# A change to a kernel

A Trainium2 kernel in raw Bass. Each change is traced through the code before it is run; then its result is given, and at the end why.

## The inputs

From the reference program:

~~~python
kernel_name = 'mk_gnn_resnorm_d4_gnn_r8_ad32a9'
~~~

The reference program's inputs, by name, type and shape:

~~~text
x: float32 [6250, 256]
src: int32 [100000]
dst: int32 [100000]
edge_type_8: int32 [100000]
L0_gnn_weight: float32 [8, 256, 256]
L0_gnn_h_bias: float32 [256]
L0_gnn_loop_weight: float32 [256, 256]
L1_gnn_W_l: float32 [256, 256]
L1_gnn_b_l: float32 [256]
L1_gnn_W_r: float32 [256, 256]
L1_gnn_gamma: float32 [256]
L1_gnn_beta: float32 [256]
L2_gnn_W0: float32 [256, 256]
L2_gnn_al0: float32 [4, 64]
L2_gnn_ar0: float32 [4, 64]
L2_gnn_W1: float32 [256, 256]
L2_gnn_al1: float32 [4, 64]
L2_gnn_ar1: float32 [4, 64]
L2_gnn_W2: float32 [256, 256]
L2_gnn_al2: float32 [4, 64]
L2_gnn_ar2: float32 [4, 64]
L3_gnn_W: float32 [256, 256]
~~~

## The kernel

This version passes the check below. Parts that the changes do not touch are left out, as marked.

~~~python
import concourse.bass as bass
from concourse import mybir
from contextlib import ExitStack
FP = mybir.dt.float32
BF = mybir.dt.bfloat16
I32 = mybir.dt.int32
ALU = mybir.AluOpType
ACT = mybir.ActivationFunctionType
AX = mybir.AxisListType
P = 128
N = 6250
E = 100000
D = 256
H = 4
DH = D // H
# ... lines 16 to 22 stand in the diff
CH = -(-T // P)
RING = 32
UG = 16
GV = 3
GRING = GV * UG
S = -(-(T + NB - 1) // RING) * RING
KG = S // UG
assert KG % GV == 1
SC = -(-(S + UG) // P)
SP_ = SC * P
RT = SC * P
NODST = 7000
NF = 5
BIG = 3.0e38
W4 = D + H
LN_EPS = 1e-5
# ... lines 39 to 44 stand in the diff
    def __init__(self, eng, sem, at=0):
        self.eng, self.sem, self.at, self.n = eng, sem, at, 0
    def done(self, ins):
        self.n += 1
        ins.then_inc(self.sem, 1)
    def met(self):
        self.eng.wait_ge(self.sem, self.at + self.n)
    def link(self, ins):
        self.done(ins)
        self.met()
def wait_apart(eng, sem, value, passed):
    eng.wait_ge(sem, value)
    eng.sem_inc(passed, 1)
def build(nc, x, src, dst, etype, w_rel, h_bias, w_loop, w_l, b_l, w_r, gamma, beta,
# ... lines 59 to 61 left out
    def sb(name, shape, dt, c=None):
        return (c or ctx).enter_context(nc.sbuf_tensor(name, shape, dt))
    def sem(name):
        if name not in sems:
            sems[name] = nc.alloc_semaphore(name=name)
        return sems[name]
    tiles_gathered = nc.alloc_semaphore(name="tiles_gathered")
    waits_met = nc.alloc_semaphore(name="waits_met")
    def clear_sems():
        numbers = sorted(s.num for s in sems.values())
        with nc.Block() as block:
            @block.gpsimd
            def _(pool):
                while numbers:
                    lo = hi = numbers.pop(0)
                    while numbers and numbers[0] == hi + 1:
                        hi = numbers.pop(0)
                    pool.sem_clear(range(lo, hi + 1))
        for s in sems.values():
# ... lines 81 to 87 stand in the diff
    cont = sb("cont", [1, SP_ // UG], FP)
    block_of = sb("block_of", [1, S], I32)
    places = sb("places", [1, NBA, 2], I32)
    valid = sb("valid", [P, NBA], FP)
    deg = sb("deg", [P, NBA], FP)
    rdeg = sb("rdeg", [P, NBA], FP)
    dinv = sb("dinv", [P, NBA], FP)
    ident = sb("ident", [P, P], FP)
    iota_f = sb("iota_f", [P, P], FP)
    iota_p = sb("iota_p", [P, 1], FP)
    ones = sb("ones", [P, P], FP)
    eps = sb("eps", [P, 1], FP)
    ps = [ctx.enter_context(nc.psum_tensor(f"ps{i}", [P, 512], FP)) for i in range(8)]
    table0 = nc.dram_tensor("table0", (R * NP, D), FP, kind="Internal").ap()
    tables = [nc.dram_tensor(f"table{i}", (NB * P, W4 if i in (2, 3, 4) else D), FP, kind="Internal").ap()
              for i in range(1, 6)]
    tiles_dram = nc.dram_tensor("tiles_dram", (RT, NF * P), FP, kind="Internal").ap()
    dloc_dram = nc.dram_tensor("dloc_dram", (SP_, P), BF, kind="Internal").ap()
# ... lines 106 to 123 stand in the diff
                nc.gpsimd.memset(dst_i[:, full, :], NODST)
                nc.gpsimd.memset(prev_i[:, full, :], NODST)
# ... lines 126 to 219 stand in the diff
                               allow_small_or_imprecise_dtypes=True)
# ... lines 221 to 241 stand in the diff
                by_inner = lambda a: a[:].unsqueeze(1).to_broadcast([P, NB, NB])
                ch.link(nc.vector.scalar_tensor_tensor(out=key[:], in0=num[:], scalar=64.0, in1=ids[:], op0=ALU.mult,
                                                       op1=ALU.add))
                ch.link(nc.vector.tensor_tensor(less[:], by_inner(key), key[:].unsqueeze(2).to_broadcast([P, NB, NB]),
                                                ALU.is_lt))
# ... lines 247 to 265 left out
                                        step[:].unsqueeze(2).to_broadcast([P, SC, NB]), ALU.is_le)
                ch.link(nc.vector.tensor_tensor(ind0[:], cum0[:].unsqueeze(1).to_broadcast([P, SC, NB]),
                                                step[:].unsqueeze(2).to_broadcast([P, SC, NB]), ALU.is_le))
                nc.vector.tensor_reduce(blk[:], ind[:], op=ALU.add, axis=AX.X)
                ch.link(nc.vector.tensor_tensor(ind0[:], ind0[:], ind[:], ALU.subtract))
# ... lines 271 to 367 stand in the diff
                           places[0:1, bass.ds(i, 1), what:what + 1].rearrange("a o w -> a (o w)"), min_val=0, max_val=top)
        return nc.s_assert_within(r, 0, top, skip_runtime_bounds_check_because=why_place)
    iters = S // RING
    slot_full = [nc.alloc_semaphore(name=f"slot_full{j}") for j in range(GRING)]
    used = [0] * GRING
    def gather_rows(pool, rows, width, table, stage, staged, step_done, u, ring, full):
        nbuf = ring // u
        def batch(i, v):
            pool.wait_ge(staged[v], i * 16 + 16)
            for j in range(v * u, (v + 1) * u):
                wait_apart(pool, step_done, i * ring + (j + 1), waits_met)
                nc.gpsimd.indirect_dma_start(
                    out=rows[:, j, 0:width], out_offset=None, in_=table,
                    in_offset=bass.IndirectOffsetOnAxis(ap=stage[:, j:j + 1], axis=0),
                ).then_inc(full[j], 16)
# ... lines 383 to 396 left out
    def aggregate(name, table, index, with_deg, after, clear):
# ... lines 398 to 403 left out
        hot_ready, step_done, added, counted = (sem(f"{q}_{name}") for q in ("hot", "step", "added", "counted"))
# ... lines 405 to 409 left out
        after.added, after.banks = added, banks
        with nc.Block() as block:
            @block.gpsimd
            def _(pool):
                if with_deg:
                    nc.gpsimd.memset(rows[:, :, D:D + 1], 1.0).then_inc(ones_set, 1)
                pool.sem_inc(step_done, RING)
                gather_rows(pool, rows, D, table, stage, staged, step_done, u8, RING, slot_full)
# ... lines 418 to 472 left out
            def _(act):
                after.act_first(act)
                for i in range(NB):
                    after.act(act, i)
                after.act_last(act)
# ... lines 478 to 497 left out
    def load(name, pairs):
        s = sem(f"load_{name}")
        with nc.Block() as block:
            @block.sync
            def _(sp):
                for out_, in_ in pairs:
# ... lines 504 to 663 stand in the diff
            self.ob_out = [sem(f"ob_out_a0{u}") for u in range(2)]
            self.w = sb("w_a0", [P, 3, 2, D], FP, c)
            self.bias = sb("bias0", [P, D], FP, c)
            self.bl = sb("bl", [P, D], FP, c)
# ... lines 668 to 682 left out
        def load_x(self, act, i):
            u = i % 2
            act.dma_start(self.xi[0:LAST, u, :], x[bass.ds(place_of(act, i, 0, (NB - 1) * P), LAST), :]).then_inc(self.x_in[u], 16)
            act.dma_start(self.xi[LAST:P, u, :], x[bass.ds(place_of(act, i, 1, N - P + LAST), P - LAST), :]).then_inc(self.x_in[u], 16)
        def act_first(self, act):
            for n, a in enumerate((w_loop, w_l, w_r)):
                act.dma_start(self.w[:, n], w_view(a)).then_inc(self.weights, 16)
            act.dma_start(self.bias[:], h_bias.partition_broadcast(P)).then_inc(self.weights, 16)
            act.dma_start(self.bl[:], b_l.partition_broadcast(P)).then_inc(self.weights, 16)
# ... lines 692 to 694 left out
        def act_x(self, act, i):
            act.wait_ge(self.x_turned, i + 1)
            nc.scalar.copy(self.xt[:, 0].rearrange("p h e -> p (h e)"), ps[4][:, 0:2 * P]).then_inc(self.xt_x, 1)
        def act(self, act, i):
            u = i % 2
            act.wait_ge(self.spread, i + 1)
            nc.scalar.activation(self.root[:], self.mv[:, 1:2], ACT.Sqrt, bias=eps[:]).then_inc(self.rooted, 1)
# ... lines 702 to 755 left out
        def turn_x(self, pe, i):
            pe.wait_ge(self.x_in[i % 2], 32 * (i // 2 + 1))
            if i:
                pe.wait_ge(self.xt_c, i)
            nc.tensor.transpose(ps[4][:, 0:P], self.xi[:, i % 2, 0:P], ident[:])
            nc.tensor.transpose(ps[4][:, P:2 * P], self.xi[:, i % 2, P:D], ident[:]).then_inc(self.x_turned, 1)
        def times(self, pe, n, half_of, bank):
            for h in range(2):
                mm = nc.tensor.matmul(bank[:, 0:D], self.xt[:, half_of, h, :], self.w[:, n, h, :], start=h == 0, stop=h == 1)
# ... lines 765 to 810 left out
            def _(act):
                act.wait_ge(s, 2)
                nc.scalar.sqrt(root[:], deg[:]).then_inc(r, 1)
# ... lines 814 to 890 left out
            def _(sp):
                sp.dma_start(gam[:], gamma.partition_broadcast(P)).then_inc(loaded, 16)
                sp.dma_start(bet[:], beta.partition_broadcast(P)).then_inc(loaded, 16)
# ... lines 894 to 909 left out
            def _(act):
                act.wait_ge(s, 4)
                nc.scalar.activation(var[:], var[:], ACT.Sqrt, bias=eps[:]).then_inc(r, 1)
# ... lines 913 to 927 left out
            def _(dve):
                ch = Chain(dve, s)
                for q in range(2):
                    ch.link(nc.vector.tensor_tensor(t[:], w[:, :, 0:D], av[:, q:q + 1, :].to_broadcast([P, 2, D]), ALU.mult))
                    for k in range(2):
                        ch.link(nc.vector.tensor_reduce(w[:, k, D + q * H:D + (q + 1) * H], heads(t[:, k, :]),
                                                        op=ALU.add, axis=AX.X))
        return w
    def first_gat_table(c, gam, bet, w):
        ob = sb("obg0", [P, B, W4], FP, c)
# ... lines 938 to 943 left out
        xt = sb("xt_g0", [P, B, 2, P], FP, c)
# ... lines 945 to 948 left out
        stored = [sem(f"stored_g0{u}") for u in range(B)]
# ... lines 950 to 952 left out
            def _(pool):
                nc.gpsimd.memset(er_all[:, NB:NBA, :], 0.0).then_inc(cleared, 1)
# ... lines 955 to 1052 left out
    LAG = 4
# ... lines 1054 to 1140 left out
            def copy_xt(self, act, i):
                act.wait_ge(self.turned, i + 1)
                if i:
                    act.wait_ge(self.mm_done, i)
                nc.scalar.activation(self.xt[:].rearrange("p h e -> p (h e)"), slot_bank[:, 0:2 * P],
                                     ACT.Relu).then_inc(self.xt_ready, 1)
# ... lines 1147 to 1276 left out
        def copy_xt(self, act, j, bank):
            act.wait_ge(self.turned, j + 1)
            if j >= 2:
                act.wait_ge(self.mm_done, j - 1)
            nc.scalar.copy(self.xt[:, j % 2].rearrange("p h e -> p (h e)"), bank[:, 0:2 * P]).then_inc(self.xt_ready, 1)
# ... lines 1282 to 1295 left out
        def store(self, sp, j):
            to = tables[4][bass.ds(place_of(sp, j, 0, (NB - 1) * P), P), :]
            sp.lower_ap_dma(to)
            sp.wait_ge(self.taken, j + 1)
            sp.dma_start(to, self.ob[:, j % OUTS]).then_inc(self.stored[j % OUTS], 16)
# ... lines 1301 to 1304 left out
        rest = tuple(range(NB - 1 - LAG, NB))
# ... lines 1306 to 1338 left out
    def aggregate_gat(name, table, beside, of_kind):
# ... lines 1340 to 1345 left out
        whole = sb(f"whole_{name}", [1, GV, 2, H, UG + 2], FP, c)
# ... lines 1347 to 1371 left out
        base, full = list(used), slot_full
# ... lines 1373 to 1377 left out
        after = of_kind(c, added, banks, moved)
        R4 = UG * H
        count = ps[7][:, 0:P]
        turned = ps[4]
# ... lines 1382 to 1395 left out
        with nc.Block() as block:
            @block.gpsimd
            def _(pool):
                pool.sem_inc(step_done, GRING)
                gather_rows(pool, rows, W4, table, stage, staged, step_done, UG, GRING, full)
# ... lines 1401 to 1428 left out
            def _(dve):
# ... lines 1430 to 1559 left out
                for k in range(KG):
# ... lines 1561 to 1596 left out
                    for j in range(13, 16):
                        accumulate(k, j, acc[j - 12])
                        if j == 14 and n:
                            first = accs(n, 0)
# ... lines 1601 to 1728 left out
    class AfterA5:
# ... lines 1730 to 1740 left out
        def act(self, act, i):
            u = i % 2
            act.wait_ge(self.spread, i + 1)
            nc.scalar.activation(self.root[:], self.mv[:, 1:2], ACT.Sqrt, bias=eps[:]).then_inc(self.rooted, 1)
            act.wait_ge(self.normed, i + 1)
            act.dma_start(out[bass.ds(place_of(act, i, 1, N - P + LAST), P - LAST), :],
                          self.ob[LAST:P, u]).then_inc(self.tail_out, 16)
            act.wait_ge(self.tail_out, 16 * (i + 1))
            act.dma_start(out[bass.ds(place_of(act, i, 0, (NB - 1) * P), LAST), :],
                          self.ob[0:LAST, u]).then_inc(self.out[u], 16)
# ... lines 1751 to 1753 left out
        def dve(self, dve, i, at):
# ... lines 1755 to 1768 left out
            elif at == 6:
# ... lines 1770 to 1772 left out
                nc.vector.tensor_scalar(self.ob[:, i % 2], here, self.mv[:, 0:1], self.rstd[:], ALU.subtract,
                                        ALU.mult).then_inc(self.normed, 1)
        def pe_first(self, pe):
            pass
# ... lines 1777 to 1805 stand in the diff
    c_row0.close()
    clear_sems()
    degrees()
    c = ExitStack()
    aggregate("a1", tables[0], rows_src, False, AfterA1(c), False)
    c.close()
    clear_sems()
# ... lines 1813 to 1815 left out
def kernel(x, src, dst, edge_type_8, L0_gnn_weight, L0_gnn_h_bias, L0_gnn_loop_weight, L1_gnn_W_l, L1_gnn_b_l,
# ... lines 1817 to 1824 left out
    def given(name, a):
        a = np.ascontiguousarray(a)
        arrays[name] = a
        return nc.dram_tensor(name, a.shape, mb.dt.from_np(a.dtype), kind="ExternalInput").ap()
# ... lines 1829 to 1840 left out
~~~

## The check

Each version is built for the chip and then run in the instruction-level simulator with its race detector on. The run must end, and the outputs must be finite and agree with the reference within bounds. A version can fail by a data race, a semaphore race, a deadlock, NaN or inf, wrong values, a read of memory that it has not written, or a refusal by the build. The simulator fills memory that was never written with NaN and refuses most reads of bytes that still belong to an earlier tile.

## Change 1, to the kernel above

~~~diff
--- before.py
+++ after.py
@@ -16,7 +16,7 @@
 R = 8
 NB = -(-N // P)
 NBA = NB + 1
-NP = NBA * P
+NP = NB * P
 LAST = N - (NB - 1) * P
 T = -(-E // P)
 TAIL = E - (T - 1) * P
@@ -39,6 +39,7 @@
 BN_EPS = 1e-5
 L2_EPS = 1e-12
 HALF = 0.5 ** 0.5
+COUNT_AT, TURNS_AT, ROWS_AFTER, WHOLE_AFTER = 4, 14, 15, 24
 def done_by(i):
     return -(-(i + 1) * (T + NB - 1) // NB)
 class Chain:
@@ -81,7 +82,6 @@
             nc.release_semaphore(s)
         sems.clear()
     cur = sb("cur", [P, NBA, D], FP)
-    agg = sb("agg", [P, NBA, W4], FP)
     rows_src = sb("rows_src", [P, SP_], I32)
     dloc = sb("dloc", [P, SP_], FP)
     mneg = sb("mneg", [P, SP_], FP)
@@ -106,18 +106,51 @@
     marks_dram = nc.dram_tensor("marks_dram", (SP_ * H, 2 * P), BF, kind="Internal").ap()
     whole_dram = nc.dram_tensor("whole_dram", (2, SP_), FP, kind="Internal").ap()
     x2_dram = nc.dram_tensor("x2_dram", (NBA * P, D), FP, kind="Internal").ap()
-    def raw_edges(c):
+    def steps_and_first_table():
+        c = ExitStack()
+        w0 = sb("w0", [P, 2, R * D], FP, c)
+        ob = sb("ob0", [P, 4, R * D], FP, c)
+        xt = sb("xt0", [P, 2, 2, P], FP, c)
         f = sb("fields", [P, SC, NF, P], FP, c)
-        c2 = ExitStack()
-        dst_i = sb("dst_i", [P, SC, P], I32, c2)
-        prev_i = sb("prev_i", [P, SC, P], I32, c2)
-        next_i = sb("next_i", [P, SC, P], I32, c2)
-        src_i = sb("src_i", [P, SC, P], I32, c2)
-        typ_i = sb("typ_i", [P, SC, P], I32, c2)
-        m, ld, st, ch_sem = sem("raw_memset"), sem("raw_loaded"), sem("raw_stored"), sem("raw_chain")
+        dst_i, prev_i, next_i, src_i, typ_i = (sb(f"{q}_i", [P, SC, P], I32, c) for q in ("dst", "prev", "next", "src", "typ"))
+        thr, first, num, zero, cum, cum0, shift, ids, key, rank = (sb(q, [P, NB], FP, c) for q in (
+            "thr", "first", "num", "zero", "cum", "cum0", "shift", "ids", "key", "rank"))
+        cnt = sb("cnt", [P, 2 * NB], FP, c)
+        step, blk, til, blk128, id_of = (sb(q, [P, SC], FP, c) for q in ("step", "blk", "til", "blk128", "id_of"))
+        til_i = sb("til_i", [P, SC], I32, c)
+        ind = sb("ind", [P, SC, NB], FP, c)
+        ind0 = sb("ind0", [P, SC, NB], FP, c)
+        brow = sb("brow", [1, SP_], FP, c)
+        crow = sb("crow", [1, SP_], FP, c)
+        wrow = sb("wrow", [1, 2, SP_], FP, c)
+        ordered = sb("ordered", [P, NBA], FP, c)
+        place_f = sb("place_f", [1, NBA, 2], FP, c)
+        cmp_lo = sb("cmp_lo", [P, NB, CH], FP, c)
+        cmp_hi = sb("cmp_hi", [P, NB, CH], FP, c)
+        less = sb("less", [P, NB, NB], FP, c)
+        at_rank = sb("at_rank", [P, NB, NB], FP, c)
+        d16 = sb("d16", [P, SC, P], BF, c)
+        as_rows = lambda a: a[:].rearrange("p a b -> p (a b)")[:, 0:SC * P].rearrange("p (c e) -> p c e", e=P)
+        ok, mrow = as_rows(at_rank), as_rows(less)
+        marks16 = sb("marks16", [P, SC, 2, P], BF, c)
+        whole = sb("whole", [P, 2, SC], FP, c)
+        (cleared, constants, made, numbered, edges_in, fields_made, tiles_stored, counted, summed, tiles_ready, masked, rows_out,
+         turned_in, copied, packed, whole_out) = (sem(f"{q}_s") for q in (
+             "cleared", "constants", "made", "numbered", "edges_in", "fields_made", "tiles_stored", "counted", "summed",
+             "tiles_ready", "masked", "rows_out", "turned_in", "copied", "packed", "whole_out"))
+        w_in, x_turned, xt_ready, mm_done, taken = (sem(f"{q}_l0") for q in ("w_in", "x_turned", "xt", "mm", "taken"))
+        groups = (0, 4, 12, NB)
+        x_in = [sem(f"x_in_l0{q}") for q in range(3)]
+        stored = [sem(f"stored_l0{u}") for u in range(4)]
+        gth = tiles_gathered
         full = CH - 1
         rest = T - 1 - full * P
         e0 = full * P * P
+        assert SC == CH
+        t0 = table0.rearrange("(r n) d -> n r d", r=R)
+        def load_x(eng, q):
+            lo, hi = groups[q], min(groups[q + 1], NB - 1)
+            eng.dma_start(cur[:, lo:hi, :], x[lo * P:hi * P, :].rearrange("(b p) d -> p b d", p=P)).then_inc(x_in[q], 16)
         with nc.Block() as block:
             @block.gpsimd
             def _(pool):
@@ -126,94 +159,18 @@
                 nc.gpsimd.memset(prev_i[0:1, 0, 0:1], -1)
                 nc.gpsimd.memset(next_i[:, full, :], NODST)
                 nc.gpsimd.memset(src_i[:, full, :], 0)
-                nc.gpsimd.memset(typ_i[:, full, :], 0)
+                nc.gpsimd.memset(typ_i[:, full, :], 0).then_inc(cleared, 1)
                 nc.gpsimd.memset(ident[:], 0.0)
+                nc.gpsimd.memset(cur[:, NB - 1:NBA, :], 0.0)
                 nc.gpsimd.memset(ones[:], 1.0)
-                nc.gpsimd.memset(eps[:], LN_EPS).then_inc(m, 1)
-                pool.wait_ge(m, 1)
+                nc.gpsimd.memset(eps[:], LN_EPS).then_inc(constants, 1)
+                pool.wait_ge(constants, 1)
                 nc.gpsimd.affine_select(out=ident[:], in_=ident[:], compare_op=ALU.not_equal, fill=1.0,
                                         base=0, pattern=[[-1, P]], channel_multiplier=1)
                 nc.gpsimd.iota(iota_f[:], [[1, P]], base=0, channel_multiplier=0,
                                allow_small_or_imprecise_dtypes=True)
                 nc.gpsimd.iota(iota_p[:], [[0, 1]], base=0, channel_multiplier=1,
-                               allow_small_or_imprecise_dtypes=True)
-            @block.sync
-            def _(sp):
-                sp.wait_ge(m, 1)
-                n = 0
-                for tile, a in ((dst_i, dst), (src_i, src), (typ_i, etype)):
-                    sp.dma_start(tile[:, 0:full, :], a[0:e0].rearrange("(c p e) -> p c e", p=P, e=P)).then_inc(ld, 16)
-                    sp.dma_start(tile[0:rest, full, :], a[e0:e0 + rest * P].rearrange("(p e) -> p e", e=P)).then_inc(ld, 16)
-                    sp.dma_start(tile[rest:rest + 1, full, 0:TAIL],
-                                 a[E - TAIL:E].rearrange("(p e) -> p e", p=1)).then_inc(ld, 16)
-                    n += 48
-                sp.dma_start(prev_i[:, 1:full, :], dst[P * P - 1:e0 - 1].rearrange("(c p e) -> p c e", p=P, e=P)).then_inc(ld, 16)
-                sp.dma_start(prev_i[1:P, 0, :], dst[P - 1:P * P - 1].rearrange("(p e) -> p e", e=P)).then_inc(ld, 16)
-                sp.dma_start(prev_i[0:1, 0, 1:P], dst[0:P - 1].rearrange("(p e) -> p e", p=1)).then_inc(ld, 16)
-                sp.dma_start(prev_i[0:rest, full, :], dst[e0 - 1:e0 - 1 + rest * P].rearrange("(p e) -> p e", e=P)).then_inc(ld, 16)
-                sp.dma_start(prev_i[rest:rest + 1, full, 0:TAIL],
-                             dst[E - TAIL - 1:E - 1].rearrange("(p e) -> p e", p=1)).then_inc(ld, 16)
-                sp.dma_start(next_i[:, 0:full, :], dst[1:e0 + 1].rearrange("(c p e) -> p c e", p=P, e=P)).then_inc(ld, 16)
-                sp.dma_start(next_i[0:rest, full, :], dst[e0 + 1:e0 + 1 + rest * P].rearrange("(p e) -> p e", e=P)).then_inc(ld, 16)
-                sp.dma_start(next_i[rest:rest + 1, full, 0:TAIL - 1],
-                             dst[E - TAIL + 1:E].rearrange("(p e) -> p e", p=1)).then_inc(ld, 16)
-                n += 16 * 8
-                sp.wait_ge(ld, n)
-        assert SC == CH
-        with nc.Block() as block:
-            @block.vector
-            def _(dve):
-                ch = Chain(dve, ch_sem)
-                nc.vector.tensor_copy(f[:, :, 0, :], dst_i[:])
-                nc.vector.tensor_copy(f[:, :, 1, :], src_i[:])
-                ch.link(nc.vector.tensor_copy(f[:, :, 2, :], typ_i[:]))
-                ch.link(nc.vector.scalar_tensor_tensor(out=f[:, :, 2, :], in0=f[:, :, 2, :], scalar=float(NP),
-                                                       in1=f[:, :, 1, :], op0=ALU.mult, op1=ALU.add))
-                nc.vector.tensor_tensor(f[:, :, 3, :], dst_i[:], prev_i[:], ALU.not_equal)
-                ch.link(nc.vector.tensor_tensor(f[:, :, 4, :], dst_i[:], next_i[:], ALU.not_equal))
-        with nc.Block() as block:
-            @block.sync
-            def _(sp):
-                sp.dma_start(tiles_dram.rearrange("(c p) w -> p c w", p=P),
-                             f[:].rearrange("p c f e -> p c (f e)")).then_inc(st, 16)
-                sp.wait_ge(st, 16)
-        c2.close()
-        return f
-    def make_steps(c, f):
-        thr = sb("thr", [P, NB], FP, c)
-        cnt = sb("cnt", [P, 2 * NB], FP, c)
-        first = sb("first", [P, NB], FP, c)
-        num = sb("num", [P, NB], FP, c)
-        zero = sb("zero", [P, NB], FP, c)
-        cum = sb("cum", [P, NB], FP, c)
-        cum0 = sb("cum0", [P, NB], FP, c)
-        shift = sb("shift", [P, NB], FP, c)
-        step = sb("step", [P, SC], FP, c)
-        ind = sb("ind", [P, SC, NB], FP, c)
-        ind0 = sb("ind0", [P, SC, NB], FP, c)
-        blk = sb("blk", [P, SC], FP, c)
-        til = sb("til", [P, SC], FP, c)
-        til_i = sb("til_i", [P, SC], I32, c)
-        blk128 = sb("blk128", [P, SC], FP, c)
-        brow = sb("brow", [1, SP_], FP, c)
-        crow = sb("crow", [1, SP_], FP, c)
-        wrow = sb("wrow", [1, 2, SP_], FP, c)
-        ids = sb("ids", [P, NB], FP, c)
-        key = sb("key", [P, NB], FP, c)
-        rank = sb("rank", [P, NB], FP, c)
-        ordered = sb("ordered", [P, NBA], FP, c)
-        place_f = sb("place_f", [1, NBA, 2], FP, c)
-        id_of = sb("id_of", [P, SC], FP, c)
-        c2 = ExitStack()
-        cmp_lo = sb("cmp_lo", [P, NB, CH], FP, c2)
-        cmp_hi = sb("cmp_hi", [P, NB, CH], FP, c2)
-        less = sb("less", [P, NB, NB], FP, c2)
-        at_rank = sb("at_rank", [P, NB, NB], FP, c2)
-        a_s, b_s, g_s, t_s = sem("steps_thr"), sem("steps_cmp"), sem("steps_sum"), sem("steps_tiles")
-        ch_sem = sem("steps_chain")
-        with nc.Block() as block:
-            @block.gpsimd
-            def _(pool):
+                               allow_small_or_imprecise_dtypes=True).then_inc(made, 1)
                 nc.gpsimd.iota(thr[:], [[P, NB]], base=0, channel_multiplier=0,
                                allow_small_or_imprecise_dtypes=True)
                 nc.gpsimd.iota(step[:], [[P, SC]], base=0, channel_multiplier=1,
@@ -221,21 +178,76 @@
                 nc.gpsimd.iota(ids[:], [[1, NB]], base=0, channel_multiplier=0,
                                allow_small_or_imprecise_dtypes=True)
                 nc.gpsimd.memset(ordered[:], float(NB))
-                nc.gpsimd.memset(zero[:], 0.0).then_inc(a_s, 1)
+                nc.gpsimd.memset(zero[:], 0.0).then_inc(numbered, 1)
+                pool.wait_ge(tiles_ready, 1)
+                pool.wait_ge(tiles_stored, 16)
+                for k in range(SC):
+                    nc.gpsimd.indirect_dma_start(
+                        out=f[:, k, :, :].rearrange("p f e -> p (f e)"), out_offset=None, in_=tiles_dram,
+                        in_offset=bass.IndirectOffsetOnAxis(ap=til_i[:, k:k + 1], axis=0)).then_inc(gth, 16)
+            @block.sync
+            def _(sp):
+                sp.wait_ge(cleared, 1)
+                for tile, a in ((dst_i, dst), (src_i, src), (typ_i, etype)):
+                    sp.dma_start(tile[:, 0:full, :], a[0:e0].rearrange("(c p e) -> p c e", p=P, e=P)).then_inc(edges_in, 16)
+                    sp.dma_start(tile[0:rest, full, :], a[e0:e0 + rest * P].rearrange("(p e) -> p e", e=P)).then_inc(edges_in, 16)
+                    sp.dma_start(tile[rest:rest + 1, full, 0:TAIL],
+                                 a[E - TAIL:E].rearrange("(p e) -> p e", p=1)).then_inc(edges_in, 16)
+                sp.dma_start(prev_i[:, 1:full, :], dst[P * P - 1:e0 - 1].rearrange("(c p e) -> p c e", p=P, e=P)).then_inc(edges_in, 16)
+                sp.dma_start(prev_i[1:P, 0, :], dst[P - 1:P * P - 1].rearrange("(p e) -> p e", e=P)).then_inc(edges_in, 16)
+                sp.dma_start(prev_i[0:1, 0, 1:P], dst[0:P - 1].rearrange("(p e) -> p e", p=1)).then_inc(edges_in, 16)
+                sp.dma_start(prev_i[0:rest, full, :], dst[e0 - 1:e0 - 1 + rest * P].rearrange("(p e) -> p e", e=P)).then_inc(edges_in, 16)
+                sp.dma_start(prev_i[rest:rest + 1, full, 0:TAIL],
+                             dst[E - TAIL - 1:E - 1].rearrange("(p e) -> p e", p=1)).then_inc(edges_in, 16)
+                sp.dma_start(next_i[:, 0:full, :], dst[1:e0 + 1].rearrange("(c p e) -> p c e", p=P, e=P)).then_inc(edges_in, 16)
+                sp.dma_start(next_i[0:rest, full, :], dst[e0 + 1:e0 + 1 + rest * P].rearrange("(p e) -> p e", e=P)).then_inc(edges_in, 16)
+                sp.dma_start(next_i[rest:rest + 1, full, 0:TAIL - 1],
+                             dst[E - TAIL + 1:E].rearrange("(p e) -> p e", p=1)).then_inc(edges_in, 16)
+                load_x(sp, 1)
+                sp.wait_ge(fields_made, 3)
+                sp.dma_start(tiles_dram.rearrange("(c p) w -> p c w", p=P),
+                             f[:].rearrange("p c f e -> p c (f e)")).then_inc(tiles_stored, 16)
+                load_x(sp, 2)
+                sp.wait_ge(constants, 1)
+                sp.dma_start(cur[0:LAST, NB - 1, :], x[(NB - 1) * P:N, :]).then_inc(x_in[2], 16)
+                for i in range(NB):
+                    sp.wait_ge(taken, 4 * i + 4)
+                    sp.dma_start(t0[i * P:(i + 1) * P, :, :], ob[:, i % 4].rearrange("p (r d) -> p r d", r=R)).then_inc(stored[i % 4], 16)
+                    if i == ROWS_AFTER:
+                        sp.wait_ge(masked, 1)
+                        sp.dma_start(dloc_dram.rearrange("(c p) e -> p c e", p=P), d16[:]).then_inc(rows_out, 16)
+                        by_step = marks_dram.rearrange("(c p h) e -> h p c e", p=P, h=H)
+                        for h in range(H):
+                            sp.dma_start(by_step[h], marks16[:].rearrange("p c q e -> p c (q e)")).then_inc(rows_out, 16)
+                    if i == WHOLE_AFTER:
+                        sp.wait_ge(packed, 1)
+                        sp.dma_start(whole_dram.rearrange("(o q) e -> o q e", o=1), wrow[:]).then_inc(whole_out, 16)
+                for u in range(4):
+                    sp.wait_ge(stored[u], 16 * -(-(NB - u) // 4))
+                sp.wait_ge(rows_out, 16 * (1 + H))
+                sp.wait_ge(whole_out, 16)
             @block.vector
             def _(dve):
-                ch = Chain(dve, ch_sem)
-                dve.wait_ge(a_s, 1)
+                ch = Chain(dve, fields_made)
+                dve.wait_ge(edges_in, 16 * 17)
+                nc.vector.tensor_copy(f[:, :, 0, :], dst_i[:])
+                nc.vector.tensor_copy(f[:, :, 1, :], src_i[:])
+                ch.link(nc.vector.tensor_copy(f[:, :, 2, :], typ_i[:]))
+                ch.done(nc.vector.scalar_tensor_tensor(out=f[:, :, 2, :], in0=f[:, :, 2, :], scalar=float(NP),
+                                                       in1=f[:, :, 1, :], op0=ALU.mult, op1=ALU.add))
+                nc.vector.tensor_tensor(f[:, :, 3, :], dst_i[:], prev_i[:], ALU.not_equal)
+                ch.done(nc.vector.tensor_tensor(f[:, :, 4, :], dst_i[:], next_i[:], ALU.not_equal))
+                ch = Chain(dve, sem("steps_chain"))
+                dve.wait_ge(numbered, 1)
                 nc.vector.tensor_tensor(cmp_hi[:], f[:, 0:CH, 0, P - 1:P].rearrange("p c o -> p o c").to_broadcast([P, NB, CH]),
                                         thr[:].unsqueeze(2).to_broadcast([P, NB, CH]), ALU.is_lt)
                 ch.link(nc.vector.tensor_scalar(num[:], thr[:], float(P), None, ALU.add))
                 ch.link(nc.vector.tensor_tensor(cmp_lo[:], f[:, 0:CH, 0, 0:1].rearrange("p c o -> p o c").to_broadcast([P, NB, CH]),
                                                 num[:].unsqueeze(2).to_broadcast([P, NB, CH]), ALU.is_lt))
                 nc.vector.tensor_reduce(cnt[:, 0:NB], cmp_hi[:], op=ALU.add, axis=AX.X)
-                ch.link(nc.vector.tensor_reduce(cnt[:, NB:2 * NB], cmp_lo[:], op=ALU.add, axis=AX.X))
-                nc.vector.tensor_copy(first[:], zero[:]).then_inc(b_s, 1)
-                dve.wait_ge(g_s, 1)
-                ch.link(nc.vector.tensor_copy(cnt[:], ps[0][:, 0:2 * NB]))
+                nc.vector.tensor_reduce(cnt[:, NB:2 * NB], cmp_lo[:], op=ALU.add, axis=AX.X).then_inc(counted, 1)
+                dve.wait_ge(summed, 1)
+                ch.link(nc.vector.tensor_copy(cnt[:], ps[6][:, 0:2 * NB]))
                 ch.link(nc.vector.tensor_copy(first[:], cnt[:, 0:NB]))
                 ch.link(nc.vector.tensor_tensor(num[:], cnt[:, NB:2 * NB], first[:], ALU.subtract))
                 ch.link(nc.vector.tensor_scalar(num[:], num[:], 1.0, None, ALU.max))
@@ -271,97 +283,106 @@
                 ch.link(nc.vector.tensor_tensor(ind[:], ind0[:], shift[:].unsqueeze(1).to_broadcast([P, SC, NB]), ALU.mult))
                 ch.link(nc.vector.tensor_reduce(til[:], ind[:], op=ALU.add, axis=AX.X))
                 ch.link(nc.vector.tensor_tensor(til[:], til[:], step[:], ALU.add))
+                nc.vector.tensor_copy(til_i[:], til[:]).then_inc(tiles_ready, 1)
                 ch.link(nc.vector.tensor_tensor(ind0[:], ind0[:], ordered[:, 0:NB].unsqueeze(1).to_broadcast([P, SC, NB]),
                                                 ALU.mult))
                 ch.link(nc.vector.tensor_reduce(id_of[:], ind0[:], op=ALU.add, axis=AX.X))
-                nc.vector.tensor_scalar(blk128[:], id_of[:], float(P), None, ALU.mult)
-                nc.vector.tensor_copy(til_i[:], til[:]).then_inc(t_s, 1)
+                ch.link(nc.vector.tensor_scalar(blk128[:], id_of[:], float(P), None, ALU.mult))
+                ch = Chain(dve, sem("rows_chain"))
+                dve.wait_ge(gth, 16 * SC)
+                d = f[:, :, 0, :]
+                ch.link(nc.vector.tensor_tensor(d, d, blk128[:].unsqueeze(2).to_broadcast([P, SC, P]), ALU.subtract))
+                ch.link(nc.vector.tensor_scalar(ok, d, 0.0, None, ALU.is_ge))
+                ch.link(nc.vector.scalar_tensor_tensor(out=ok, in0=d, scalar=float(P), in1=ok,
+                                                       op0=ALU.is_lt, op1=ALU.mult))
+                ch.link(nc.vector.scalar_tensor_tensor(out=d, in0=d, scalar=1.0, in1=ok, op0=ALU.add, op1=ALU.mult))
+                ch.link(nc.vector.tensor_scalar(d, d, -1.0, None, ALU.add))
+                nc.vector.tensor_copy(d16[:], d)
+                nc.vector.tensor_scalar(mrow, ok, BIG, -BIG, ALU.mult, ALU.add)
+                ch.link(nc.vector.tensor_tensor(f[:, :, 3, :], f[:, :, 3, :], ok, ALU.mult))
+                nc.vector.tensor_tensor(f[:, :, 4, :], f[:, :, 4, :], ok, ALU.mult)
+                ch.link(nc.vector.tensor_tensor(ok, ok, f[:, :, 3, :], ALU.subtract))
+                nc.vector.tensor_scalar(marks16[:, :, 0, :], f[:, :, 3, :], -BIG, None, ALU.mult)
+                nc.vector.tensor_scalar(marks16[:, :, 1, :], f[:, :, 4, :], -BIG, None, ALU.mult)
+                nc.vector.tensor_reduce(whole[:, 0, :], f[:, :, 3, :], op=ALU.max, axis=AX.X)
+                ch.link(nc.vector.tensor_reduce(whole[:, 1, :], f[:, :, 4, :], op=ALU.max, axis=AX.X))
+                nc.vector.tensor_scalar(whole[:], whole[:], -BIG, None, ALU.mult).then_inc(masked, 1)
+                for k in range(SC):
+                    col = slice(k * P, (k + 1) * P)
+                    dve.wait_ge(turned_in, k + 1)
+                    nc.vector.tensor_copy(dloc[:, col], ps[6][:, 0:P])
+                    nc.vector.tensor_copy(mneg[:, col], ps[6][:, P:2 * P])
+                    nc.vector.tensor_copy(rows_src[:, col], ps[6][:, 2 * P:3 * P])
+                    nc.vector.tensor_copy(row0[:, col], ps[6][:, 3 * P:4 * P])
+                    nc.vector.tensor_copy(crow[:, col], ps[7][0:1, 0:P])
+                    nc.vector.tensor_copy(wrow[:, :, col], ps[7][0:1, P:3 * P].rearrange("o (q e) -> o q e", q=2))
+                    nc.vector.tensor_copy(brow[:, col], ps[7][0:1, 3 * P:4 * P]).then_inc(copied, 1)
+                dve.wait_ge(copied, SC)
+                nc.vector.tensor_copy(cont[:], crow[:].rearrange("o (k u) -> o u k", u=UG)[:, 0])
+                nc.vector.tensor_copy(block_of[:], brow[:, 0:S]).then_inc(packed, 1)
+            @block.scalar
+            def _(act):
+                load_x(act, 0)
+                for r in range(R):
+                    act.dma_start(w0[:, :, r * D:(r + 1) * D], w_view(w_rel[r])).then_inc(w_in, 16)
+                def copy_xt(i):
+                    act.wait_ge(x_turned, i + 1)
+                    nc.scalar.copy(xt[:, i % 2].rearrange("p h e -> p (h e)"), ps[4 + i % 2][:, 0:2 * P]).then_inc(xt_ready, 1)
+                copy_xt(0)
+                for i in range(NB):
+                    for n in range(4):
+                        act.wait_ge(mm_done, 4 * i + n + 1)
+                        if n == 0 and i >= 4:
+                            act.wait_ge(stored[i % 4], 16 * (i // 4))
+                        nc.scalar.copy(ob[:, i % 4, n * 512:(n + 1) * 512], ps[n][:, 0:512]).then_inc(taken, 1)
+                        if n == 0 and i + 1 < NB:
+                            copy_xt(i + 1)
             @block.tensor
             def _(pe):
-                pe.wait_ge(b_s, 1)
-                nc.tensor.matmul(ps[0][:, 0:2 * NB], ones[:], cnt[:], start=True, stop=True).then_inc(g_s, 1)
-        c2.close()
-        sf = f
-        ok = sb("ok", [P, SC, P], FP, c)
-        d16 = sb("d16", [P, SC, P], BF, c)
-        mrow = sb("mrow", [P, SC, P], FP, c)
-        marks16 = sb("marks16", [P, SC, 2, P], BF, c)
-        whole = sb("whole", [P, 2, SC], FP, c)
-        gth, cal, st = tiles_gathered, sem("steps_rows"), sem("steps_stored")
-        with nc.Block() as block:
-            @block.gpsimd
-            def _(pool):
-                for k in range(SC):
-                    nc.gpsimd.indirect_dma_start(
-                        out=sf[:, k, :, :].rearrange("p f e -> p (f e)"), out_offset=None, in_=tiles_dram,
-                        in_offset=bass.IndirectOffsetOnAxis(ap=til_i[:, k:k + 1], axis=0)).then_inc(gth, 16)
-                pool.wait_ge(gth, 16 * SC)
-        ch2 = sem("rows_chain")
-        with nc.Block() as block:
-            @block.vector
-            def _(dve):
-                ch = Chain(dve, ch2)
-                d = sf[:, :, 0, :]
-                ch.link(nc.vector.tensor_tensor(d, d, blk128[:].unsqueeze(2).to_broadcast([P, SC, P]), ALU.subtract))
-                ch.link(nc.vector.tensor_scalar(ok[:], d, 0.0, None, ALU.is_ge))
-                ch.link(nc.vector.scalar_tensor_tensor(out=ok[:], in0=d, scalar=float(P), in1=ok[:],
-                                                       op0=ALU.is_lt, op1=ALU.mult))
-                ch.link(nc.vector.scalar_tensor_tensor(out=d, in0=d, scalar=1.0, in1=ok[:], op0=ALU.add, op1=ALU.mult))
-                ch.link(nc.vector.tensor_scalar(d, d, -1.0, None, ALU.add))
-                nc.vector.tensor_copy(d16[:], d)
-                nc.vector.tensor_scalar(mrow[:], ok[:], BIG, -BIG, ALU.mult, ALU.add)
-                ch.link(nc.vector.tensor_tensor(sf[:, :, 3, :], sf[:, :, 3, :], ok[:], ALU.mult))
-                nc.vector.tensor_tensor(sf[:, :, 4, :], sf[:, :, 4, :], ok[:], ALU.mult)
-                ch.link(nc.vector.tensor_tensor(ok[:], ok[:], sf[:, :, 3, :], ALU.subtract))
-                nc.vector.tensor_scalar(marks16[:, :, 0, :], sf[:, :, 3, :], -BIG, None, ALU.mult)
-                nc.vector.tensor_scalar(marks16[:, :, 1, :], sf[:, :, 4, :], -BIG, None, ALU.mult)
-                nc.vector.tensor_reduce(whole[:, 0, :], sf[:, :, 3, :], op=ALU.max, axis=AX.X)
-                ch.link(nc.vector.tensor_reduce(whole[:, 1, :], sf[:, :, 4, :], op=ALU.max, axis=AX.X))
-                nc.vector.tensor_scalar(whole[:], whole[:], -BIG, None, ALU.mult).then_inc(cal, 1)
-            @block.sync
-            def _(sp):
-                sp.wait_ge(cal, 1)
-                sp.dma_start(dloc_dram.rearrange("(c p) e -> p c e", p=P), d16[:]).then_inc(st, 16)
-                by_step = marks_dram.rearrange("(c p h) e -> h p c e", p=P, h=H)
-                for h in range(H):
-                    sp.dma_start(by_step[h], marks16[:].rearrange("p c q e -> p c (q e)")).then_inc(st, 16)
-                sp.wait_ge(st, 16 * (1 + H))
-        tr, cp = sem("turned"), sem("turned_copied")
-        with nc.Block() as block:
-            @block.tensor
-            def _(pe):
-                for k in range(SC):
+                def turn_x(i):
+                    for q in range(3):
+                        if i == groups[q]:
+                            pe.wait_ge(x_in[q], 32 if q == 2 else 16)
+                    if i >= 2:
+                        pe.wait_ge(xt_ready, i - 1)
+                    to = ps[4 + i % 2]
+                    nc.tensor.transpose(to[:, 0:P], cur[:, i, 0:P], ident[:])
+                    nc.tensor.transpose(to[:, P:2 * P], cur[:, i, P:D], ident[:]).then_inc(x_turned, 1)
+                def count_steps():
+                    pe.wait_ge(counted, 1)
+                    nc.tensor.matmul(ps[6][:, 0:2 * NB], ones[:], cnt[:], start=True, stop=True).then_inc(summed, 1)
+                def turn_steps(k):
                     if k:
-                        pe.wait_ge(cp, 2 * k)
-                    for j, a in enumerate((sf[:, k, 0, :], mrow[:, k, :], sf[:, k, 1, :], sf[:, k, 2, :])):
-                        nc.tensor.transpose(ps[j][:, 0:P], a, ident[:]).then_inc(tr, 1)
-                    nc.tensor.transpose(ps[4][:, 0:P], ok[:, k, :], ident[:])
+                        pe.wait_ge(copied, k)
+                    else:
+                        pe.wait_ge(masked, 1)
+                    for j, a in enumerate((f[:, k, 0, :], mrow[:, k, :], f[:, k, 1, :], f[:, k, 2, :])):
+                        nc.tensor.transpose(ps[6][:, j * P:(j + 1) * P], a, ident[:])
+                    nc.tensor.transpose(ps[7][:, 0:P], ok[:, k, :], ident[:])
                     for q in range(2):
-                        nc.tensor.transpose(ps[6][0:1, q * P:(q + 1) * P], whole[:, q, k:k + 1], ident[:])
-                    nc.tensor.transpose(ps[5][0:1, 0:P], blk[:, k:k + 1], ident[:]).then_inc(tr, 1)
-            @block.vector
-            def _(dve):
-                for k in range(SC):
-                    col = slice(k * P, (k + 1) * P)
-                    dve.wait_ge(tr, 5 * k + 5)
-                    nc.vector.tensor_copy(dloc[:, col], ps[0][:, 0:P])
-                    nc.vector.tensor_copy(mneg[:, col], ps[1][:, 0:P])
-                    nc.vector.tensor_copy(rows_src[:, col], ps[2][:, 0:P])
-                    nc.vector.tensor_copy(row0[:, col], ps[3][:, 0:P])
-                    nc.vector.tensor_copy(crow[:, col], ps[4][0:1, 0:P])
-                    nc.vector.tensor_copy(wrow[:, :, col], ps[6][0:1, 0:2 * P].rearrange("o (q e) -> o q e", q=2))
-                    nc.vector.tensor_copy(brow[:, col], ps[5][0:1, 0:P]).then_inc(cp, 2)
-        ch3, wst = sem("pack_chain"), sem("whole_stored")
-        with nc.Block() as block:
-            @block.vector
-            def _(dve):
-                ch = Chain(dve, ch3)
-                nc.vector.tensor_copy(cont[:], crow[:].rearrange("o (k u) -> o u k", u=UG)[:, 0])
-                ch.link(nc.vector.tensor_copy(block_of[:], brow[:, 0:S]))
-            @block.sync
-            def _(sp):
-                sp.dma_start(whole_dram.rearrange("(o q) e -> o q e", o=1), wrow[:]).then_inc(wst, 16)
-                sp.wait_ge(wst, 16)
+                        nc.tensor.transpose(ps[7][0:1, (q + 1) * P:(q + 2) * P], whole[:, q, k:k + 1], ident[:])
+                    nc.tensor.transpose(ps[7][0:1, 3 * P:4 * P], blk[:, k:k + 1], ident[:]).then_inc(turned_in, 1)
+                pe.wait_ge(made, 1)
+                turn_x(0)
+                turn_x(1)
+                for i in range(NB):
+                    if i == COUNT_AT:
+                        count_steps()
+                    elif 0 <= i - TURNS_AT < SC:
+                        turn_steps(i - TURNS_AT)
+                    pe.wait_ge(xt_ready, i + 1)
+                    for n in range(4):
+                        if i == 0:
+                            pe.wait_ge(w_in, 32 * (n + 1))
+                        else:
+                            pe.wait_ge(taken, 4 * (i - 1) + n + 1)
+                        for h in range(2):
+                            mm = nc.tensor.matmul(ps[n][:, 0:512], xt[:, i % 2, h, :], w0[:, h, n * 512:(n + 1) * 512],
+                                                  start=h == 0, stop=h == 1)
+                        mm.then_inc(mm_done, 1)
+                    if i + 2 < NB:
+                        turn_x(i + 2)
+        c.close()
     why_place = "make_steps places blocks at their first rows, and their last rows inside the output"
     def place_of(eng, i, what, top):
         r = eng.value_load(places[0:1, i, what:what + 1] if isinstance(i, int) else
@@ -504,160 +525,8 @@
                     sp.dma_start(out_, in_).then_inc(s, 16)
                 sp.wait_ge(s, 16 * len(pairs))
     B = 4
-    def side_by_side(eng, early, late, ahead=2):
-        whole = (NBA - ahead) // B
-        for i in range(ahead):
-            early(i, i % B)
-        with eng.Fori(0, whole) as it:
-            for u in range(B):
-                early(it * B + (u + ahead), (u + ahead) % B)
-                late(it * B + u, u)
-        for i in range(whole * B, NBA):
-            if i + ahead < NBA:
-                early(i + ahead, (i + ahead) % B)
-            late(i, i % B)
-    def project(name, weights, widths, fill, fill_links, on_act, on_dve, dve_links=0, ob=None, table=None, keep=False,
-                act_copy=None, act_after=None):
-        c = ExitStack()
-        act_copy = act_copy or nc.scalar.copy
-        nb = sb(f"nb_{name}", [P, B, D], FP, c)
-        xt = sb(f"xt_{name}", [P, B, 2, P], FP, c)
-        filled, turned, xt_ready, mm_done = (sem(f"{q}_{name}") for q in ("filled", "turned", "xt", "mm"))
-        taken_a, taken_d, kept, ob_free = (sem(f"{q}_{name}") for q in ("takena", "takend", "kept", "obfree"))
-        fch, dch = sem(f"fillchain_{name}"), sem(f"takechain_{name}")
-        after_done = sem(f"after_{name}")
-        stored = [sem(f"stored_{name}{u}") for u in range(B)]
-        nt, la, ld = len(widths), len(on_act), len(on_dve)
-        sets = B if nt == 1 else 1
-        pst = ps[nt * sets:][:B]
-        if len(pst) < B:
-            pst = pst[:2]
-        start = [sum(widths[:n]) for n in range(nt)]
-        def bank(u, n):
-            return ps[(u % sets) * nt + n]
-        def take(eng, i, u, tiles, taken, links=0):
-            if not tiles:
-                return
-            if ob is not None:
-                eng.wait_ge(ob_free, i + 1)
-            ch = Chain(eng, dch, i * links)
-            for n, f in tiles.items():
-                eng.wait_ge(mm_done, i * nt + (B * nt + n + 1))
-                f(ch, i, u, bank(u, n)[:, 0:widths[n]]).then_inc(taken, 1)
-            assert ch.n == links
-        with nc.Block() as block:
-            @block.vector
-            def _(dve):
-                def early(i, u):
-                    dve.wait_ge(turned, i + 1)
-                    if keep:
-                        dve.wait_ge(kept, i + 1)
-                    ch = Chain(dve, fch, i * fill_links)
-                    fill(ch, i, nb[:, u, :]).then_inc(filled, 1)
-                    assert ch.n == fill_links
-                side_by_side(dve, early, lambda i, u: take(dve, i, u, on_dve, taken_d, dve_links), ahead=3)
-            @block.scalar
-            def _(act):
-                act.sem_inc(turned, B)
-                act.sem_inc(xt_ready, B)
-                act.sem_inc(mm_done, B * nt)
-                if keep:
-                    act.sem_inc(kept, B)
-                if la:
-                    act.sem_inc(taken_a, sets * la)
-                if ld:
-                    act.sem_inc(taken_d, sets * ld)
-                if ob is not None:
-                    act.sem_inc(ob_free, B)
-                if act_after:
-                    act.sem_inc(after_done, B)
-                def early(i, u):
-                    act.wait_ge(turned, i + (B + 1))
-                    act.wait_ge(mm_done, i * nt + nt)
-                    act_copy(xt[:, u, :, :].rearrange("p h e -> p (h e)"),
-                             pst[u % len(pst)][:, 0:2 * P]).then_inc(xt_ready, 1)
-                    if keep:
-                        act_copy(cur[:, bass.ds(i, 1), :].rearrange("p o w -> p (o w)"),
-                                 nb[:, u, :]).then_inc(kept, 1)
-                def late(i, u):
-                    take(act, i, u, on_act, taken_a)
-                    if act_after:
-                        act.wait_ge(taken_d, i * ld + (sets + 1) * ld)
-                        act.wait_ge(after_done, i + 1)
-                        act_after(i, u).then_inc(after_done, 1)
-                side_by_side(act, early, late)
-            @block.tensor
-            def _(pe):
-                def early(i, u):
-                    to = pst[u % len(pst)]
-                    pe.wait_ge(filled, i + 1)
-                    pe.wait_ge(xt_ready, i + (B + 1 - len(pst)))
-                    nc.tensor.transpose(to[:, 0:P], nb[:, u, 0:P], ident[:])
-                    nc.tensor.transpose(to[:, P:2 * P], nb[:, u, P:D], ident[:]).then_inc(turned, 1)
-                def late(i, u):
-                    pe.wait_ge(xt_ready, i + (B + 1))
-                    for n in range(nt):
-                        if n in on_act:
-                            pe.wait_ge(taken_a, i * la + (list(on_act).index(n) + 1))
-                        else:
-                            pe.wait_ge(taken_d, i * ld + (list(on_dve).index(n) + 1))
-                        for h in range(2):
-                            mm = nc.tensor.matmul(bank(u, n)[:, 0:widths[n]], xt[:, u, h, :],
-                                                  weights[:, h, start[n]:start[n] + widths[n]],
-                                                  start=h == 0, stop=h == 1)
-                        mm.then_inc(mm_done, 1)
-                side_by_side(pe, early, late)
-            @block.sync
-            def _(sp):
-                if ob is None:
-                    return
-                def store(it, u):
-                    i = it * B + u
-                    to = table(sp, i)
-                    sp.lower_ap_dma(to)
-                    if la:
-                        wait_apart(sp, taken_a, i * la + (sets + 1) * la, waits_met)
-                    if ld:
-                        sp.wait_ge(taken_d, i * ld + (sets + 1) * ld)
-                    sp.dma_start(to, ob[:, u]).then_inc(stored[u], 16)
-                def done(it, u):
-                    sp.wait_ge(stored[u], it * 16 + 16)
-                    sp.sem_inc(ob_free, 1)
-                for u in range(B):
-                    store(0, u)
-                    if u >= 2:
-                        done(0, u - 2)
-                with sp.Fori(1, NBA // B) as it:
-                    for u in range(B):
-                        store(it, u)
-                        if u >= 2:
-                            done(it, u - 2)
-                        else:
-                            done(it - 1, u + 2)
-                for u in range(NBA % B):
-                    store(NBA // B, u)
-                for u in range(B):
-                    sp.wait_ge(stored[u], 16 * (NBA // B + (u < NBA % B)))
-        c.close()
-    def blk1(a, i):
-        return a[:, bass.ds(i, 1), 0:D].rearrange("p o w -> p (o w)")
-    def copied(ch, i, nb):
-        return nc.vector.tensor_copy(nb, blk1(cur, i))
     def w_view(w):
         return w.rearrange("(h p) n -> p h n", p=P)
-    def layer0():
-        ob = sb("ob0", [P, B, R * D], FP, c0)
-        with nc.Block() as block:
-            @block.sync
-            def _(sp):
-                sp.wait_ge(x_loaded, 16 * (2 + R))
-        def to_ob(eng_copy, n):
-            return lambda ch, i, u, b: eng_copy(ob[:, u, n * 512:(n + 1) * 512], b)
-        t0 = table0.rearrange("(r n) d -> n r d", r=R)
-        project("l0", w0, [512] * 4, copied, 0,
-                {0: to_ob(nc.scalar.copy, 0), 1: to_ob(nc.scalar.copy, 1), 2: to_ob(nc.scalar.copy, 2)},
-                {3: to_ob(nc.vector.tensor_copy, 3)},
-                ob=ob, table=lambda sp, i: t0[bass.ds(i * P, P), :, :])
     class AfterA0:
         def __init__(self, c):
             self.x_in = [sem(f"x_in_a0{u}") for u in range(2)]
@@ -1777,29 +1646,10 @@
         def pe(self, pe, i, at):
             pass
     c_row0 = ExitStack()
-    row0 = sb("row0", [P, SP_], I32, c_row0)
-    c0 = ExitStack()
-    w0 = sb("w0", [P, 2, R * D], FP, c0)
-    x_loaded = nc.alloc_semaphore(name="x_loaded")
-    zero = sem("cur_cleared")
-    with nc.Block() as block:
-        @block.gpsimd
-        def _(pool):
-            nc.gpsimd.memset(cur[:, NB - 1:NBA, :], 0.0).then_inc(zero, 1)
-        @block.scalar
-        def _(act):
-            act.wait_ge(zero, 1)
-            for to, of in [(cur[:, 0:NB - 1, :], x[0:(NB - 1) * P, :].rearrange("(b p) d -> p b d", p=P)),
-                           (cur[0:LAST, NB - 1, :], x[(NB - 1) * P:N, :])] + [
-                               (w0[:, :, r * D:(r + 1) * D], w_view(w_rel[r])) for r in range(R)]:
-                act.dma_start(to, of).then_inc(x_loaded, 16)
-    c = ExitStack()
-    make_steps(c, raw_edges(c))
-    c.close()
+    row0 = c_row0.enter_context(nc.sbuf_tensor("row0", [P, SP_], I32, side="right"))
+    steps_and_first_table()
     clear_sems()
-    layer0()
-    c0.close()
-    clear_sems()
+    agg = sb("agg", [P, NBA, W4], FP)
     c = ExitStack()
     aggregate("a0", table0, row0, True, AfterA0(c), True)
     c.close()
~~~

### Trace

1. The diff, hunk by hunk.
   - `NP` goes from 6400 to 6272, which changes `table0` and the factor on the type field.
   - New constants are `COUNT_AT, TURNS_AT, ROWS_AFTER, WHOLE_AFTER = 4, 14, 15, 24`.
   - `agg` moves from the start to after the first table.
   - `raw_edges`, `make_steps`, `project` and `layer0` merge into `steps_and_first_table`, one Block. Banks 0-3 take products, 4-5 turn x, 6-7 serve steps. New semaphores include `w_in`, `x_in`, `taken`, `masked`, `copied` and `packed`.
   - `ok` and `mrow` become views of `at_rank` and `less`.
   - `row0` is allocated on the right side, and the x and weight loads move into the Block.

2. Sizes. NB = 49, NBA = 50, LAST = 106, T = 782, CH = SC = 7, SP_ = 896. The largest row index is 7·6272 + 6249 = 50153, below 8·6272 = 50176. `t0` is written for i = 0..48, which is 6272 rows in each of 8 types. Padding edges hold type 0 and source 0, row 0. Every row is written; the shrink of `NP` closes.

3. Space, because the scratch now lives beside `cur`. In bytes per partition: `w0` 16384, `ob` 32768, `xt` 2048, `f` 17920, five int tiles 17920, `less` and `at_rank` 19208, the two `cmp` tiles 2744, the two `ind` tiles 2744, `brow`, `crow` and `wrow` 14336, `d16`, `marks16` and `whole` 5432, small ones about 3120. That makes about 134624. The outer tiles are `cur` 51200, `rows_src`, `dloc` and `mneg` 10752, `row0` 3584, `block_of` 3328, others about 4970. The total is near 208460, against about 212990 usable. It fits. `agg`, 52000 bytes, comes after `c.close()`, and `row0` on the other side does not disturb the stack.

4. The edge fields. Pool increments `cleared` after the last edge memset, and SP waits for it. Nine plus eight loads give 17, and DVE waits `16 * 17`, the total. `fields_made` is 1 after the linked copy, then 2 and 3; SP's store waits for 3. Could the gathers overwrite `f` too early? Pool waits `tiles_ready` 1, which follows DVE's reads in `cmp_hi` and `cmp_lo`, and `tiles_stored` 16. DVE then waits `16 * SC` = 112 on `gth`. All closed.

5. The views. `as_rows` takes the first 896 of 2401 floats. The printed code uses `less` and `at_rank` before the linked `tiles_ready` chain and writes `ok` only after it, on the same engine with links between. `mrow` is written after `ok`, and `masked` is raised by the last instruction. No overlap is visible, though the ranking lines are partly left out.

6. Banks 6 and 7. `count_steps` at i = 4 waits `counted`, writes bank 6, and DVE reads it after `summed`. `turn_steps(0)` at i = 14 waits `masked`, later than that read. For k = 3 PE waits `copied` 3, raised by the last of DVE's seven copies, so both banks are free. The seventh is k = 6 at i = 20. `ps[7][0:1, P:3P]` and `3P:4P` are written before `turned_in`. Bank order holds.

7. Banks 4 and 5 with `xt`. `turn_x(i)` for i ≥ 2 waits `xt_ready` i-1, so copy i-2 has left that bank. `copy_xt(i + 1)` runs after `mm_done` 4i+1, so products of i-1 have finished with that half of `xt`. For i = 48 no further turn is issued. For banks 0-3, PE waits `taken` 4(i-1)+n+1, the exact copy of bank n. Closed.

8. `cur` loads. `x_in[0]` and `x_in[1]` get 16 each, waited as 16. `x_in[2]` gets 32 from blocks 12-47 and the tail block, waited as 32. The tail load waits `constants`, after the memset of `cur[:, NB - 1:NBA]`. Each wait demands the whole sum.

9. Deadlock. PE at i = 14 waits `masked`, which needs gathers, which need SP's store, issued before SP enters its loop. At i = 15 SP waits `masked`, needing nothing from later stores. At i = 24 SP waits `packed`; turns end at PE's i = 20, while ACT at 20 needs only slot 0's store of block 16. No cycle appears.

10. `ob` and `stored`. ACT at i = 4 waits `stored[0]` 16. SP stores block 4 only after ACT has taken it, so one store per slot semaphore is in flight. That closes.

11. The weights. ACT issues eight loads in a row, `act.dma_start(w0[:, :, r * D:(r + 1) * D], w_view(w_rel[r])).then_inc(w_in, 16)`, all on `w_in`, with no wait between. PE at i = 0 runs `pe.wait_ge(w_in, 32 * (n + 1))`: 32, 64, 96, 128. Only the last is the total. Does 32 mean r = 0 and 1 have landed? The Trainium skill's DMA page says a DMA finishes on up to 16 engines independently, and that completion is not FIFO per issuing queue. It warns that two DMAs in flight sharing one semaphore can pass a wait early by the later one's increments. Here 32 may be made from increments of r = 2..7, while columns 0..511 are incomplete and the n = 0 matmul reads them.

12. Does something else order these reads? PE's earlier waits are `made`, `x_in[0]` and `xt_ready` 1, none of which depends on weights. `x_in[0]` belongs to an earlier DMA on the same queue and says nothing of later ones. The removed `layer0` waited `x_loaded` for `16 * (2 + R)`, the complete sum, before any use; that wait went away. So waits at 32, 64 and 96 can be met by different increments.

13. Weighing. Space, banks, aliasing and the wait cycle all close. The partial waits on `w_in` remain: the fault is present in the first block's products whatever the timing, though wrong bytes would need late completion. It is first a matter of ambiguous increments, with a data race on `w0` behind it. A detector that takes one queue's DMAs as ordered would let it through. The forecast is a semaphore race at `w_in`.

Verdict before the run: it fails with a semaphore race (chance of passing: 40 in 100).

### Result

The version failed with a semaphore race.

~~~text
SemaphoreRace: PE (I-954) waits for semaphore $166 w_in_l0 >= 32, which can be met by Activation (I-401) (incremented it to 16), Activation (I-402) (incremented it to 32) and also by Activation (I-407) (incremented it to 112), Activation (I-408) (incremented it to 128): on hardware the wait may pass after either.
~~~

## Trying a fix

Step 11 found this fault. PE (I-954) is the n = 0 wait on `w_in_l0`; ACT's I-401 and I-402 bring it to 32, and I-407 and I-408 are later weight loads. A repair must give each pair of loads its own semaphore, waited at its total.

~~~diff
--- before.py
+++ after.py
@@ -139,5 +139,6 @@
              "cleared", "constants", "made", "numbered", "edges_in", "fields_made", "tiles_stored", "counted", "summed",
              "tiles_ready", "masked", "rows_out", "turned_in", "copied", "packed", "whole_out"))
-        w_in, x_turned, xt_ready, mm_done, taken = (sem(f"{q}_l0") for q in ("w_in", "x_turned", "xt", "mm", "taken"))
+        x_turned, xt_ready, mm_done, taken = (sem(f"{q}_l0") for q in ("x_turned", "xt", "mm", "taken"))
+        w_in = [sem(f"w_in_l0{n}") for n in range(4)]
         groups = (0, 4, 12, NB)
         x_in = [sem(f"x_in_l0{q}") for q in range(3)]
@@ -325,5 +326,5 @@
                 load_x(act, 0)
                 for r in range(R):
-                    act.dma_start(w0[:, :, r * D:(r + 1) * D], w_view(w_rel[r])).then_inc(w_in, 16)
+                    act.dma_start(w0[:, :, r * D:(r + 1) * D], w_view(w_rel[r])).then_inc(w_in[r // 2], 16)
                 def copy_xt(i):
                     act.wait_ge(x_turned, i + 1)
@@ -374,5 +375,5 @@
                     for n in range(4):
                         if i == 0:
-                            pe.wait_ge(w_in, 32 * (n + 1))
+                            pe.wait_ge(w_in[n], 32)
                         else:
                             pe.wait_ge(taken, 4 * (i - 1) + n + 1)
~~~

Product n reads columns 512n to 512n + 511, filled by r = 2n and 2n + 1. Those two loads now supply exactly the 32 awaited, so no other load can satisfy the wait. Three more semaphores are allocated and cleared with the rest, and no memory is added. Every other printed DMA wait takes a full sum or has one transfer in flight. The left-out lines and the closely filled memory remain the risk. Chance of passing: 85 in 100.

The patched version passed the check.

The pass confirms that the three hunks together satisfy the check; it tests none alone, and the patched version was not run on a chip. The patch cures the fault: each product waits for its two loads, so the staged overlap stays. It takes three more semaphores. The try's "must" is too strict: one wait for the whole 128 before the first product would also remove the ambiguity, but it would give up the staged waits. The forecast's "Every other printed DMA wait" goes too far: for `self.x_in[i % 2]` in `turn_x`, the order of the next loads rests on left-out lines.

## Why change 1 failed

The deciding rule is from the Trainium skill's DMA page: up to 16 engines finish independently, so a partial count on a semaphore shared by DMAs in flight does not show which load landed. Before the change, `layer0` waited for the whole sum, `16 * (2 + R)` = 160, before any product. A chip is exposed too: the page reports stale data from this pattern on trn2, though this kernel was not run on one.

The trace in hindsight. The forecast before the run was right, and by the true cause. Steps 11 and 12 decided it, and both hold. Recounted: 134624 bytes of scratch, 16·17 edge increments, `copied` 3 at k = 3, turns ending at i = 20, the store of block 16 for ACT at 20.

Step 5 is false where it says that the printed code uses both `less` and `at_rank`: of the two tiles only the use of `less` is printed before the views. What it says of `at_rank` rests on left-out lines. The message confirms only the wait for 32; 64 and 96 follow by the same arithmetic. Step 13's doubt is settled: the detector does not take these loads on one queue as finishing in order. The patched version keeps the views, banks and scratch tiles, and the check has no objection there.

To carry over. When one wait for all of several DMA loads is split into staged waits, check every increment of its semaphore that a wait does not count. It is safe when it is ordered after the wait, or after the increments that the wait counts; ordered after neither, it can stand in for one of them, even when the loads come from one issuing queue.
